# A change to a kernel

A Trainium2 kernel in raw Bass. Each change is traced through the code before it is run; then its result is given, and at the end why.

## The inputs

From the reference program:

~~~python
kernel_name = 'mk_audio_tower_d1_tok_audfeat512_r4_9cf363'
~~~

The reference program's inputs, by name, type and shape:

~~~text
x: float32 [64, 750, 2]
L0_tok_W: float32 [256, 128]
L0_tok_b: float32 [128]
L0_tok_gamma: float32 [128]
L0_tok_beta: float32 [128]
L0_attn_in_proj_w: float32 [384, 128]
L0_attn_in_proj_b: float32 [384]
L0_attn_out_proj_w: float32 [128, 128]
L0_attn_out_proj_b: float32 [128]
L0_attn_t: float32 [8]
L0_ffn_router_w: float32 [16, 128]
L0_ffn_gate_w: float32 [16, 128, 256]
L0_ffn_up_w: float32 [16, 128, 256]
L0_ffn_down_w: float32 [16, 256, 128]
~~~

## The kernel

This version passes the check below. Parts that the changes do not touch are left out, as marked.

~~~python
from contextlib import ExitStack
import numpy as np
import concourse.bass as bass
from concourse import mybir
F32 = mybir.dt.float32
U32 = mybir.dt.uint32
I32 = mybir.dt.int32
ALU = mybir.AluOpType
ACT = mybir.ActivationFunctionType
AX_X = mybir.AxisListType.X
P = 128
B = 64
S = 10
T = S // 2
D = 128
H = 8
DH = D // H
E = 16
F = 256
TOPK = 2
TOK = B * S
CHUNKS = S + 1
WROW = 2 * F + F
MAXB = TOK // P
NOV = (TOK * TOPK - E) // P
# ... lines 26 to 33 stand in the diff
FAR = -1e30
C_ID = 0
C_TRI = C_ID + P
C_ONE = C_TRI + P
C_HEAD = C_ONE + P
C_IOTA = C_HEAD + (2 * S - 1) * H
C_EBASE = C_IOTA + E
C_PAR = C_EBASE + TOPK * E
C_DIST = C_PAR + P
C_HALF = C_DIST + T * S
C_THR = C_HALF + T
C_BLK = C_THR + MAXB - 1
C_DST = C_BLK + NOV
C_TOK = C_DST + TOPK * T
C_WQKV = C_TOK + T
C_WOUT = C_WQKV + 3 * D
# ... lines 50 to 52 left out
C_END = C_BQKV + 3
def constants():
    p = np.arange(P)
    c = np.zeros((P, C_WQKV), np.float32)
    c[:, C_ID:C_ID + P] = np.eye(P)
    c[:, C_TRI:C_TRI + P] = p[:, None] < p[None, :]
# ... lines 59 to 65 stand in the diff
    c[:, C_HALF:C_HALF + T] = -0.5
    c[:, C_THR:C_THR + MAXB - 1] = P * np.arange(1, MAXB)
    c[:, C_BLK:C_BLK + NOV] = np.arange(NOV)
# ... lines 69 to 72 left out
def audio_tower(nc, first, rows_d, gb, t_head, table, toks, expert_w, out):
    with ExitStack() as ctx:
        def sb(name, shape, dt=F32):
            return ctx.enter_context(nc.sbuf_tensor(name, shape, dt))
        def sem(name):
            return ctx.enter_context(nc.semaphore(name))
        ps = ctx.enter_context(nc.psum_tensor("ps", [P, 8, 512], F32))
# ... lines 80 to 87 left out
        cst = sb("cst", [P, C_END])
        expW = sb("expW", [P, E * WROW])
# ... lines 90 to 99 left out
        hb = sb("hb", [P, T, D])
# ... lines 101 to 111 left out
        prod = sb("prod", [P, T, S * P])
        sT = sb("sT", [S * H, T, P])
        mx = sb("mx", [P, 2, H])
        den = sb("den", [P, 2, H])
        rden = sb("rden", [P, 2, H])
# ... lines 117 to 123 stand in the diff
        oh = sb("oh", [P, T, TOPK, E])
        count0 = sb("count0", [1, E])
        chosen = sb("chosen", [1, E])
# ... lines 127 to 129 left out
        spick = sb("spick", [P, T, TOPK, TOPK, E])
        slot = sb("slot", [P, T, TOPK], U32)
        ovm = sb("ovm", [1, E, MAXB - 1])
        nov = sb("nov", [1, E])
        novi = sb("novi", [1, E])
        eom = sb("eom", [1, NOV, E])
        eov = sb("eov", [1, NOV, E])
        eof = sb("eof", [1, NOV])
        eof2 = sb("eof2", [1, NOV])
        eob = sb("eob", [1, NOV])
        eor = sb("eor", [1, NOV])
# ... lines 141 to 161 stand in the diff
        in_ln = sem("in_ln")
        in_head = sem("in_head")
        in_table = sem("in_table")
        in_expert = sem("in_expert")
# ... lines 166 to 168 left out
        s_blank = sem("s_blank")
# ... lines 170 to 196 left out
        a_ps = sem("a_ps")
# ... lines 198 to 204 stand in the diff
        wrc_ps = sem("wrc_ps")
# ... lines 206 to 214 left out
        cnt_ps = sem("cnt_ps")
# ... lines 216 to 235 stand in the diff
        yt_ready = sem("yt_ready")
        comb_ps = sem("comb_ps")
        yb_in = [sem(f"yb_in{n}") for n in range(2)]
        fin_ready = sem("fin_ready")
        s_out = sem("s_out")
        ident = cst[:, C_ID:C_ID + P]
        outW = cst[:, C_WOUT:C_WOUT + D]
        routeW = cst[:, C_WROUTE:C_WROUTE + E]
        KEYS, VALUES, QUERIES = 0, 2, 6
# ... lines 245 to 256 stand in the diff
                query.rearrange("p (r b) -> p r b", r=2).unsqueeze(1).broadcast_to([P, b - a, 2, B]),
                kT[:, a * B:b * B].rearrange("p (k b) -> p k b", k=b - a).unsqueeze(2)
                .broadcast_to([P, b - a, 2, B]), ALU.mult)
# ... lines 260 to 271 left out
        def stream_ps(t):
# ... lines 273 to 281 stand in the diff
            sp.dma_start(xw[:, :], first).then_inc(in_first, 16)
            sp.dma_start(headT[:, :], t_head.partition_broadcast(2)).then_inc(in_head, 16)
            sp.wait_ge(s_blank, 2)
            sp.wait_ge(in_table, 16)
# ... lines 286 to 313 stand in the diff
            with sp.If(n_over > 1):
                with sp.Fori(1, NOV) as i:
# ... lines 316 to 331 stand in the diff
                nc.gpsimd.tensor_tensor(rstd[:, a:b], mve[:, a:b], cst[:, C_HALF + a:C_HALF + b],
# ... lines 333 to 337 left out
            nc.gpsimd.tensor_tensor(hb[:, :, :], h[:, :, :], gbo[:, 2, :].unsqueeze(1).broadcast_to([P, T, D]),
                                    ALU.add).then_inc(hb_ready, 1)
# ... lines 340 to 344 left out
            for t in range(T):
                pool.wait_ge(x2_ready, t + 1)
                nc.gpsimd.tensor_copy(pay[:, 1, t, 0:D], pay[:, 0, t, 0:D]).then_inc(twin_ready, 1)
                pool.wait_ge(w_ready, t + 1)
                pool.wait_ge(slot_ready, t + 1)
                for j in range(TOPK):
# ... lines 351 to 372 stand in the diff
            act.dma_start(tokB[0:1, :], rows_d).then_inc(in_rows, 16)
            act.dma_start(gbo[:, :, :].rearrange("p a d -> p (a d)"), gb.partition_broadcast(P)).then_inc(in_ln, 16)
            act.dma_start(cst[:, :], table).then_inc(in_table, 16)
# ... lines 376 to 381 left out
            nc.scalar.copy(wrc[:, :], ps[:, IDLE, 2 * P:2 * P + E]).then_inc(wrc_ready, 1)
            act.wait_ge(wor_ps, 1)
            nc.scalar.copy(wor[:, :], ps[:, IDLE, 3 * P:3 * P + E]).then_inc(wor_ready, 1)
            for t in range(0, T, 2):
                act.wait_ge(xnT_ps, t + 1)
                nc.scalar.copy(*twice(t)).then_inc(xnT_even, 1)
            act.wait_ge(qk_ps, 1)
            nc.scalar.activation(kT[:, :], ps[:, KEYS:KEYS + 2, :].rearrange("p a b -> p (a b)")[:, 0:TOK],
                                 ACT.Identity, bias=cst[:, C_BQKV + 1:C_BQKV + 2]).then_inc(k_ready, 1)
# ... lines 391 to 405 left out
            def take_residual():
                act.wait_ge(hbT_ps, 1)
                nc.scalar.copy(hbT[:, 0:4, :].rearrange("p t b -> p (t b)"), ps[:, HEADS[0], :])
                nc.scalar.copy(hbT[:, 4, :], ps[:, HEADS[1], 2 * P:3 * P]).then_inc(hbT_ready, 1)
            def normalised(t):
# ... lines 411 to 421 left out
                nc.scalar.activation(pay[:, 0, t, 0:D], stream_ps(t), ACT.Identity,
# ... lines 423 to 429 stand in the diff
                nc.scalar.activation(pay[:, 1, t, D + 1:D + 2], ed[:, t:t + 1], ACT.Copy,
                                     scale=pay[:, 0, t, D + 1:D + 2]).then_inc(w_ready, 1)
# ... lines 432 to 449 left out
            normalised(3)
# ... lines 451 to 491 stand in the diff
            def mark(ins):
                count[0] += 1
                ins.then_inc(dv, 1)
                return count[0]
            def need(step):
                dve.wait_ge(dv, step)
            nc.vector.memset(tokB[:, :], 0.0).then_inc(tokB_clear, 1)
# ... lines 499 to 505 stand in the diff
                    dve.wait_ge(proj_ps, t + 1)
                    got = mark(nc.vector.bn_stats(stats[:, t, :], ps[:, t, 0:D]))
# ... lines 508 to 514 left out
                nc.vector.tensor_scalar(mve[:, a:b], mv[:, a:b, 1], EPS_TOK, None, ALU.add).then_inc(var_ready, 1)
# ... lines 516 to 554 left out
            need(mark(nc.vector.tensor_tensor(
                bias[:, :, :].rearrange("r t (k h) -> r (t k) h", h=H),
# ... lines 557 to 563 stand in the diff
            def multiply(i, a, b):
                products(nc.vector, i, ps[:, QUERIES, i * P:(i + 1) * P], a, b).then_inc(prod_first, 1)
            def minus_max(i):
# ... lines 567 to 570 left out
                nc.vector.tensor_tensor(s, s, mx[:, b, :].unsqueeze(1).broadcast_to([P, S, H]),
                                        ALU.subtract).then_inc(sub_ready, 1)
# ... lines 573 to 589 left out
            def route(i):
# ... lines 591 to 595 left out
                nc.vector.tensor_tensor(
                    oh[:, i, :, :], cst[:, C_IOTA:C_IOTA + E].unsqueeze(1).broadcast_to([P, TOPK, E]),
                    topi[:, i, 0:TOPK].unsqueeze(2).broadcast_to([P, TOPK, E]), ALU.is_equal).then_inc(oh_ready, 1)
                nc.vector.tensor_tensor(gap[:, i:i + 1], top[:, i, 1:2], top[:, i, 0:1], ALU.subtract)
            def slots(t):
# ... lines 601 to 603 left out
                need(mark(nc.vector.tensor_tensor(
                    spick[:, t, :, :, :], oh[:, t, :, :].unsqueeze(2).broadcast_to([P, TOPK, TOPK, E]),
                    rank.unsqueeze(1).broadcast_to([P, TOPK, TOPK, E]), ALU.mult)))
# ... lines 607 to 612 stand in the diff
            minus_max(0)
# ... lines 614 to 625 left out
            weigh(3)
# ... lines 627 to 731 stand in the diff
            def keep_clock(n, bank=IDLE):
                for _ in range(n):
                    mm(ps[:, bank, 0:P], zeros[:, :], zeros[:, :], start=True, stop=True)
# ... lines 735 to 739 left out
            for t in range(T):
                mm(ps[:, t, 0:D], ones[:, :], tokB[:, 0:D], start=True, stop=False)
                for c in range(2):
                    a = (2 * t + c) * B
                    last = mm(ps[:, t, 0:D], xT[:, a:a + P], tokW[:, c, :], start=False, stop=(c == 1))
                last.then_inc(proj_ps, 1)
# ... lines 746 to 771 left out
            for k in range(S):
                last = values(k)
            last.then_inc(v_ps, 1)
            def scores(i, first=0, end=S):
# ... lines 776 to 786 left out
                for k in range(first, end):
# ... lines 788 to 790 left out
                    last = mm(o, cst[:, w:w + S * H], prod[:, i, k * P:(k + 1) * P], start=False, stop=(k == S - 1))
                if end == S:
                    last.then_inc(sT_ps, 1)
            def scores_T(i):
                pe.wait_ge(sT_ready, i + 1)
                nc.tensor.transpose(ps[:, SCORES[i], 0:S * H], sT[:, i, :],
                                    cst[0:S * H, C_ID:C_ID + S * H]).then_inc(scores_ps, 1)
            def residual_T():
                pe.wait_ge(q_ready, 1)
                pe.wait_ge(hb_ready, 1)
# ... lines 801 to 812 stand in the diff
                last.then_inc(o_ps, 1)
            def logits(i):
                mm(logits_ps(i), hbT[:, i, :], wrc[:, :], start=True, stop=False)
                pe.wait_ge(oT_ready, i + 1)
                mm(logits_ps(i), oT[:, i, :], wor[:, :], start=False, stop=True).then_inc(lg_ps, 1)
            def project(i):
                mm(stream_ps(i), ident, hb[:, i, :], start=True, stop=False)
                mm(stream_ps(i), oT[:, i, :], outW, start=False, stop=True).then_inc(a_ps, 1)
            def ranks(i):
                if i >= 1:
                    pe.wait_ge(slot_ready, i)
# ... lines 824 to 858 left out
            sum_keys(3)
# ... lines 860 to 947 stand in the diff
           L0_attn_out_proj_w, L0_attn_out_proj_b, L0_attn_t, L0_ffn_router_w, L0_ffn_gate_w,
           L0_ffn_up_w, L0_ffn_down_w):
    import numpy as _np
# ... lines 951 to 961 left out
    data = {
        "first": _np.concatenate([x_t, tok_w], axis=1),
        "rows": _np.concatenate([_np.asarray(L0_tok_b), inb[:D]]).reshape(1, 2 * D),
        "gb": _np.concatenate([_np.asarray(v) for v in (L0_tok_gamma, L0_tok_beta, L0_attn_out_proj_b)]),
        "t_head": _np.asarray(L0_attn_t),
# ... lines 967 to 973 stand in the diff
    arrays, args = {}, []
    for name in _ARGS:
        v = a(data[name])
        arrays[name + "_dram"] = v
        args.append(nc.dram_tensor(name + "_dram", v.shape, _mybir.dt.from_np(v.dtype), kind="ExternalInput").ap())
# ... lines 979 to 982 left out
~~~

## The check

Each version is built for the chip and then run in the instruction-level simulator with its race detector on. The run must end, and the outputs must be finite and agree with the reference within bounds. A version can fail by a data race, a semaphore race, a deadlock, NaN or inf, wrong values, a read of memory that it has not written, or a refusal by the build. The simulator fills memory that was never written with NaN and refuses most reads of bytes that still belong to an earlier tile.

## Change 1, to the kernel above

~~~diff
--- before.py
+++ after.py
@@ -26,8 +26,9 @@
 BLK = E + 1
 ROWS = E * TOK
 ROW = D + 3
-TAIL = 4
-NBUF = 4
+TAIL = 5
+SENT = BLK - TAIL
+NEAR = 4
 FILL = 10
 EPS_TOK = 1e-3
 EPS_LN = 1e-5
@@ -59,7 +60,7 @@
     c[:, C_ONE:C_ONE + P] = 1.0
     c[:, C_HEAD + (S - 1) * H:C_HEAD + S * H] = (p[:, None] // DH == np.arange(H)[None, :]) * DH ** -0.5
     c[:, C_IOTA:C_IOTA + E] = np.arange(E)
-    c[0, C_EBASE:C_EBASE + E] = np.arange(E) * TOK
+    c[0, C_EBASE:C_EBASE + E] = np.arange(E) * TOK + 1
     c[0:2, C_PAR:C_PAR + P] = np.arange(2)[:, None] == p[None, :] // B
     q = 2 * np.arange(T)[None, :, None] + np.arange(2)[:, None, None]
     c[0:2, C_DIST:C_DIST + T * S] = (-(q - np.arange(S)[None, None, :]) ** 2.0).reshape(2, T * S)
@@ -117,7 +118,6 @@
         v = sb("v", [P, S * D])
         prodv = sb("prodv", [P, 3, S * D])
         oT = sb("oT", [P, T, P])
-        h2 = sb("h2", [P, T, D])
         pay = sb("pay", [P, TOPK, T, ROW])
         top = sb("top", [P, T, 8])
         topi = sb("topi", [P, T, 8], U32)
@@ -141,21 +141,22 @@
         eor2 = sb("eor2", [1, NOV])
         ctl = sb("ctl", [1, 1 + 2 * NOV], I32)
         blank = sb("blank", [P, FILL, ROW])
-        xs = sb("xs", [P, NBUF, ROW])
-        meta = sb("meta", [P, BLK + NOV, 3])
-        xsT = sb("xsT", [P, NBUF, P])
-        sg = sb("sg", [P, NBUF, F])
-        hid = sb("hid", [P, 2, F])
-        hidT = sb("hidT", [P, 2, 2, P])
-        ys = sb("ys", [P, NBUF, D])
-        yi = sb("yi", [P, NBUF], U32)
+        pose = sb("pose", [P, T, NEAR])
+        near = prod[:, 0:2, :].rearrange("p t c -> p (t c)").rearrange("p (t c) -> p t c", t=T)
+        xs = sb("xs", [P, BLK, ROW])
+        xsT = sb("xsT", [P, NEAR, P])
+        sg = sb("sg", [P, 3, F])
+        hidT = sb("hidT", [P, 3, F])
+        expO = sb("expO", [P, WROW])
+        ys = sb("ys", [P, SENT, D])
         yb = sb("yb", [P, T, TOPK, D])
-        iota = sb("iota", [P, TOK])
-        comb = sb("comb", [P, TAIL, TOK])
+        iota = sb("iota", [P, TOK + NEAR * P])
+        comb = prod[:, 2:T, :].rearrange("p t c -> p (t c)")[:, 0:TAIL * TOK].rearrange("p (n c) -> p n c", n=TAIL)
         yt = sb("yt", [P, TAIL, D])
         acc = sb("acc", [P, T, D])
         fin = sb("fin", [P, T, D])
-        disp = nc.dram_tensor("disp", [ROWS, ROW], F32).ap()
+        sent = nc.dram_tensor("sent", [ROWS + P, ROW], F32).ap()
+        disp = sent[1:1 + ROWS, :]
         ybuf = nc.dram_tensor("ybuf", [TOPK * TOK, D], F32).ap()
         in_first = sem("in_first")
         in_rows = sem("in_rows")
@@ -198,7 +199,6 @@
         al = sem("al")
         stats_ready = sem("stats_ready")
         x2_ready = sem("x2_ready")
-        h2_ready = sem("h2_ready")
         hbT_ps = sem("hbT_ps")
         hbT_ready = sem("hbT_ready")
         rs_ready = sem("rs_ready")
@@ -216,20 +216,23 @@
         slot_ready = sem("slot_ready")
         ctl_ready = sem("ctl_ready")
         s_disp = sem("s_disp")
-        xs_in = [sem(f"xs_in{u}") for u in range(NBUF)]
+        pose_ready = sem("pose_ready")
+        near_pool = sem("near_pool")
+        near_dve = sem("near_dve")
+        xg_ps = sem("xg_ps")
+        xg_ready = sem("xg_ready")
+        meta_in = sem("meta_in")
+        xs_in = [sem(f"xs_in{e}") for e in range(NEAR, BLK)]
+        over_in = sem("over_in")
         xs_over = sem("xs_over")
-        xs_used = sem("xs_used")
         xsT_ps = sem("xsT_ps")
         xsT_ready = sem("xsT_ready")
         g_ps = sem("g_ps")
         sg_ready = sem("sg_ready")
         hid_ready = sem("hid_ready")
-        hidT_ps = sem("hidT_ps")
-        hidT_ready = sem("hidT_ready")
         y_ps = sem("y_ps")
         y_ready = sem("y_ready")
-        y_taken = sem("y_taken")
-        y_out = [sem(f"y_out{u}") for u in range(NBUF)]
+        y_out = sem("y_out")
         in_toks = sem("in_toks")
         y_clear = sem("y_clear")
         comb_ready = sem("comb_ready")
@@ -245,12 +248,12 @@
         SCORES = (5, 0, 4, 3, 6)
         HEADS, ROUTE = (1, 7), 2
         IDLE = 5
-        FREED = 6
         ON_DVE = 3
-        GATE, ROWS_T, HID_T, RESULT = (0, 1, 3, 4), 5, 6, (7, 2)
-        FIRST_ROWS = (5, 6, 7)
+        ON_POOL = 3
+        NEAR_ROWS = 5
+        COMBINED = (0, 4)
+        GATE, ROWS_T, RESULT = (3, 6, 7), 2, (1, 5)
         HALVES = ((0, 3), (3, T))
-        SENT_Y = BLK - TAIL
         def products(engine, i, query, a=0, b=S):
             return engine.tensor_tensor(
                 prod[:, i, a * P:b * P].rearrange("p (k r b) -> p k r b", k=b - a, r=2),
@@ -273,9 +276,24 @@
             return ps[:, HEADS[t % 2], P:P + D]
         def ranks_ps():
             return ps[:, ROUTE, 0:TOPK * E]
-        OVER_ROWS = 3
         def combined(t):
-            return ps[:, (1, 5)[t // 4], (t % 4) * D:(t % 4 + 1) * D]
+            n = int(t >= HALVES[1][0])
+            c = (t - HALVES[n][0]) * D
+            return ps[:, COMBINED[n], c:c + D]
+        def base_matmuls(t):
+            nc.tensor.matmul(combined(t), ident, hb[:, t, :], start=t in (HALVES[0][0], HALVES[1][0]), stop=False,
+                             skip_group_check=True)
+            nc.tensor.matmul(combined(t), oT[:, t, :], outW, start=False, stop=True, skip_group_check=True)
+        def near_slots(engine, t, a=0, b=NEAR):
+            return engine.tensor_tensor(
+                near[:, t, a * P:b * P].rearrange("p (e s) -> p e s", s=P),
+                iota[:, TOK + a * P:TOK + b * P].rearrange("p (e s) -> p e s", s=P),
+                pose[:, t, a:b].unsqueeze(2).broadcast_to([P, b - a, P]), ALU.is_equal)
+        def landed(engine, e):
+            if e < NEAR:
+                engine.wait_ge(meta_in, 16)
+            else:
+                engine.wait_ge(xs_in[e - NEAR], 16)
         block = ctx.enter_context(nc.Block())
         @block.sync
         def _(sp):
@@ -286,28 +304,28 @@
             sp.dma_start(disp.rearrange("(p n r) c -> p n (r c)", p=P, r=FILL),
                          blank[:, :, :].rearrange("p r c -> p (r c)").unsqueeze(1)
                          .broadcast_to([P, ROWS // P // FILL, FILL * ROW])).then_inc(s_filled, 16)
-            for g in range(0, E, NBUF):
-                sp.dma_start(expW[:, g * WROW:(g + NBUF) * WROW],
-                             expert_w[:, g * WROW:(g + NBUF) * WROW]).then_inc(in_expert, 16)
+            for g in range(0, E, 4):
+                sp.dma_start(expW[:, g * WROW:(g + 4) * WROW],
+                             expert_w[:, g * WROW:(g + 4) * WROW]).then_inc(in_expert, 16)
             sp.dma_start(iota[:, :], toks.partition_broadcast(P)).then_inc(in_toks, 16)
             sp.wait_ge(zeros_set, 1)
             sp.dma_start(ybuf.rearrange("(p n) c -> p n c", p=P),
                          zeros[:, :].unsqueeze(1).broadcast_to([P, TOPK * T, D])).then_inc(y_clear, 16)
             sp.wait_ge(s_disp, 16 * T * TOPK)
-            for u in range(NBUF):
-                sp.dma_start(xs[:, u, :], disp[u * TOK:u * TOK + P, :]).then_inc(xs_in[u], 16)
-            with sp.Fori(1, E // NBUF) as g:
-                for u in range(NBUF):
-                    row = sp.snap((g * NBUF + u) * TOK)
-                    sp.wait_ge(xs_used, g * NBUF + (u - NBUF + 1))
-                    sp.dma_start(xs[:, u, :], disp[bass.ds(row, P), :]).then_inc(xs_in[u], 16)
+            def rows_in(e):
+                sp.dma_start(xs[:, e, :], disp[e * TOK:e * TOK + P, :]).then_inc(xs_in[e - NEAR], 16)
+            rows_in(NEAR)
+            sp.dma_start(xs[:, 0:NEAR, D:ROW], disp.rearrange("(e r) c -> r e c", e=E)[0:P, 0:NEAR, D:ROW]
+                         ).then_inc(meta_in, 16)
+            for e in range(NEAR + 1, E):
+                rows_in(e)
             sp.wait_ge(ctl_ready, 1)
             n_over = sp.value_load(ctl[0:1, 0:1], min_val=0, max_val=NOV)
+            weights = sp.value_load(ctl[0:1, 1:2], min_val=0, max_val=E - 1) * WROW
             row = sp.value_load(ctl[0:1, 1 + NOV:2 + NOV], min_val=0, max_val=ROWS // P - 1) * P
-            sp.wait_ge(xs_used, E - NBUF + 1)
-            sp.dma_start(xs[:, 0, :], disp[bass.ds(row, P), :]).then_inc(xs_in[0], 16)
-            for u in range(NBUF):
-                sp.wait_ge(y_out[u], 16 * (SENT_Y // NBUF + (u < SENT_Y % NBUF)))
+            sp.dma_start(xs[:, E, :], disp[bass.ds(row, P), :]).then_inc(xs_in[E - NEAR], 16)
+            sp.dma_start(expO[:, :], expert_w[:, bass.ds(weights, WROW)]).then_inc(over_in, 16)
+            sp.wait_ge(y_out, 16 * SENT)
             yv = ybuf.rearrange("(p t j) c -> p t j c", p=P, j=TOPK)
             for n, (a, b) in enumerate(HALVES):
                 sp.dma_start(yb[:, a:b, :, :], yv[:, a:b, :, :]).then_inc(yb_in[n], 16)
@@ -316,16 +334,21 @@
                     with sp.If(i < n_over):
                         row = sp.snap(sp.value_load(ctl[0:1, bass.ds(i + (1 + NOV), 1)],
                                                     min_val=0, max_val=ROWS // P - 1) * P)
-                        sp.wait_ge(comb_ps, i + (TAIL - 1))
+                        weights = sp.snap(sp.value_load(ctl[0:1, bass.ds(i + 1, 1)],
+                                                        min_val=0, max_val=E - 1) * WROW)
+                        sp.wait_ge(comb_ps, 2 * i + 2 * (TAIL - 1))
                         sp.dma_start(xs[:, 0, :], disp[bass.ds(row, P), :]).then_inc(xs_over, 16)
-            sp.wait_ge(fin_ready, 1)
-            sp.dma_start(out.rearrange("b (t r) d -> r b t d", r=2)[0], fin[0:B, :, :]).then_inc(s_out, 16)
-            sp.wait_ge(s_out, 16 * 2)
+                        sp.dma_start(expO[:, :], expert_w[:, bass.ds(weights, WROW)]).then_inc(xs_over, 16)
+            for n, (a, b) in enumerate(HALVES):
+                sp.wait_ge(fin_ready, n + 1)
+                sp.dma_start(out.rearrange("b (t r) d -> r b t d", r=2)[0, :, a:b, :], fin[0:B, a:b, :]
+                             ).then_inc(s_out, 16)
+            sp.wait_ge(s_out, 16 * 4)
         @block.gpsimd
         def _(pool):
             nc.gpsimd.memset(blank[:, :, :], 0.0).then_inc(s_blank, 1)
             pool.wait_ge(s_blank, 1)
-            nc.gpsimd.memset(blank[:, :, D:ROW], float(4 * TOPK * TOK)).then_inc(s_blank, 1)
+            nc.gpsimd.memset(blank[:, :, D:ROW].bitcast(U32), 4 * TOPK * TOK).then_inc(s_blank, 1)
             pool.wait_ge(in_table, 16)
             def power(n, a, b):
                 pool.wait_ge(var_ready, n)
@@ -351,22 +374,19 @@
                     if j == 1:
                         pool.wait_ge(twin_ready, t + 1)
                     nc.gpsimd.indirect_dma_start(
-                        out=disp, out_offset=bass.IndirectOffsetOnAxis(ap=slot[:, t, j:j + 1], axis=0),
+                        out=sent, out_offset=bass.IndirectOffsetOnAxis(ap=slot[:, t, j:j + 1], axis=0),
                         in_=pay[:, j, t, :], in_offset=None).then_inc(s_disp, 16)
-            def scatter(u, done):
+                if t < ON_POOL:
+                    pool.wait_ge(in_toks, 16)
+                    pool.wait_ge(pose_ready, t + 1)
+                    near_slots(nc.gpsimd, t).then_inc(near_pool, 1)
+            pool.wait_ge(y_clear, 16)
+            for e in range(SENT):
+                pool.wait_ge(y_ready, e + 1)
                 nc.gpsimd.indirect_dma_start(
-                    out=ybuf, out_offset=bass.IndirectOffsetOnAxis(ap=yi[:, u:u + 1], axis=0),
-                    in_=ys[:, u, :], in_offset=None, bounds_check=TOPK * TOK - 1,
-                    oob_is_err=False).then_inc(done, 16)
-            pool.wait_ge(y_clear, 16)
-            with pool.Fori(0, SENT_Y // NBUF) as g:
-                for u in range(NBUF):
-                    pool.wait_ge(y_ready, g * NBUF + (u + 1))
-                    pool.sem_inc(y_taken, 1)
-                    scatter(u, y_out[u])
-            for e in range(SENT_Y // NBUF * NBUF, SENT_Y):
-                pool.wait_ge(y_ready, e + 1)
-                scatter(e % NBUF, y_out[e % NBUF])
+                    out=ybuf, out_offset=bass.IndirectOffsetOnAxis(ap=xs[:, e, D:D + 1].bitcast(U32), axis=0),
+                    in_=ys[:, e, :], in_offset=None, bounds_check=TOPK * TOK - 1,
+                    oob_is_err=False).then_inc(y_out, 16)
         @block.scalar
         def _(act):
             act.wait_ge(tokB_clear, 1)
@@ -423,7 +443,6 @@
                                      bias=nmr[:, t:t + 1], scale=rstd[:, t:t + 1]).then_inc(x2_ready, 1)
                 act.wait_ge(al, 6 * t + 4)
                 nc.scalar.activation(ed1[:, t:t + 1], ed[:, t:t + 1], ACT.Ln, bias=ones[:, 0:1]).then_inc(al, 1)
-                nc.scalar.copy(h2[:, t, :], stream_ps(t)).then_inc(h2_ready, 1)
                 act.wait_ge(al, 6 * t + 5)
                 nc.scalar.activation(pay[:, 0, t, D + 1:D + 2], ed1[:, t:t + 1], ACT.Exp, scale=-1.0).then_inc(al, 1)
                 act.wait_ge(al, 6 * t + 6)
@@ -451,41 +470,36 @@
             take_heads(4)
             normalised(4)
             nc.scalar.activation(actw[:, :], ones[0:1, 0:1], ACT.Silu)
-            def take_rows(b, src, e, bank=ROWS_T):
-                act.wait_ge(xsT_ps, e + 1)
-                nc.scalar.copy(xsT[:, b, :], ps[:, bank, 0:P]).then_inc(xsT_ready, 1)
-                nc.scalar.copy(meta[:, bass.ds(e, 1), :].rearrange("p a c -> p (a c)"),
-                               xs[:, src, D:ROW]).then_inc(xs_used, 1)
+            def take_rows(e):
+                act.wait_ge(xsT_ps, e - NEAR + 1)
+                nc.scalar.copy(xsT[:, e % NEAR, :], ps[:, ROWS_T, 0:P]).then_inc(xsT_ready, 1)
             def silu(b, e):
                 act.wait_ge(g_ps, e + 1)
                 nc.scalar.activation(sg[:, b, :], ps[:, GATE[b], 0:F], ACT.Silu).then_inc(sg_ready, 1)
             def take_result(b, n, e):
                 act.wait_ge(y_ps, e + 1)
                 nc.scalar.copy(yt[:, n, :], ps[:, RESULT[b], 0:D]).then_inc(yt_ready, 1)
-            AHEAD = 3
-            for e in range(AHEAD):
-                take_rows(e, e, e, FIRST_ROWS[e])
-            with act.Fori(0, E // NBUF - 1) as g:
-                for u in range(NBUF):
-                    silu(u, g * NBUF + u)
-                    take_rows((u + AHEAD) % NBUF, (u + AHEAD) % NBUF, g * NBUF + (u + AHEAD))
-            for e in range(E - NBUF, BLK):
-                silu(e % NBUF, e)
-                if e + AHEAD < BLK:
-                    take_rows((e + AHEAD) % NBUF, (e + AHEAD) % NBUF, e + AHEAD)
-                if e - 2 >= SENT_Y:
-                    take_result(e % 2, e - 2 - SENT_Y, e - 2)
-            for e in range(BLK - 2, BLK):
-                take_result(e % 2, e - SENT_Y, e)
+            for e in range(2):
+                silu(e, e)
+            for e in range(BLK):
+                if e + 2 < BLK:
+                    silu((e + 2) % 3, e + 2)
+                if e >= SENT:
+                    take_result(e % 2, e - SENT, e)
+                if e + NEAR < BLK:
+                    take_rows(e + NEAR)
             n_over = act.value_load(ctl[0:1, 0:1], min_val=0, max_val=NOV)
             with act.If(n_over > 1):
                 with act.Fori(1, NOV) as i:
                     with act.If(i < n_over):
-                        take_rows(0, 0, i + E, OVER_ROWS)
+                        act.wait_ge(xsT_ps, i + (BLK - NEAR))
+                        nc.scalar.copy(xsT[:, 0, :], ps[:, ROWS_T, 0:P]).then_inc(xsT_ready, 1)
                         silu(0, i + E)
                         take_result(0, 0, i + E)
-            act.wait_ge(fin_ready, 1)
-            act.dma_start(out.rearrange("b (t r) d -> r b t d", r=2)[1], fin[B:P, :, :]).then_inc(s_out, 16)
+            for n, (a, b) in enumerate(HALVES):
+                act.wait_ge(fin_ready, n + 1)
+                act.dma_start(out.rearrange("b (t r) d -> r b t d", r=2)[1, :, a:b, :], fin[B:P, a:b, :]
+                              ).then_inc(s_out, 16)
         @block.vector
         def _(dve):
             count = [0]
@@ -499,7 +513,7 @@
             nc.vector.memset(zeros[:, :], 0.0).then_inc(zeros_set, 1)
             nc.vector.memset(eps[:, :], EPS_LN)
             nc.vector.memset(ones[:, :], 1.0).then_inc(ones_set, 1)
-            nc.vector.memset(ctl[:, :], 0).then_inc(hid_ready, 1)
+            nc.vector.memset(ctl[:, :], 0)
             dve.wait_ge(in_ln, 16)
             def centre(n, a, b):
                 for t in range(a, b):
@@ -557,7 +571,7 @@
                 cst[0:2, C_DIST:C_DIST + T * S].unsqueeze(2).broadcast_to([2, T * S, H]),
                 sig[:, 3, :].unsqueeze(1).broadcast_to([2, T * S, H]), ALU.mult)))
             nc.vector.tensor_scalar(bias[:, :, :], bias[:, :, :], FAR, None, ALU.max).then_inc(bias_ready, 1)
-            nc.vector.tensor_copy(pay[:, :, :, D], cst[:, C_DST:C_TOK].rearrange("p (j t) -> p j t", j=TOPK))
+            nc.vector.tensor_copy(pay[:, :, :, D].bitcast(U32), cst[:, C_DST:C_TOK].rearrange("p (j t) -> p j t", j=TOPK))
             nc.vector.tensor_copy(pay[:, :, :, D + 2], cst[:, C_TOK:C_WQKV].unsqueeze(1).broadcast_to([P, TOPK, T]))
             dve.wait_ge(qk_ps, 2)
             dve.wait_ge(k_ready, 1)
@@ -607,6 +621,9 @@
                 with nc.allow_low_precision(reason="row numbers: whole, below 2**24, so exact in fp32 and uint32"):
                     nc.vector.tensor_reduce(slot[:, t, :], spick[:, t, :, :, :].rearrange("p j i e -> p j (i e)"),
                                             AX_X, ALU.add).then_inc(slot_ready, 1)
+            def place(t):
+                nc.vector.tensor_reduce(pose[:, t, :], spick[:, t, :, :, 0:NEAR].rearrange("p j i e -> p e (j i)"),
+                                        AX_X, ALU.add).then_inc(pose_ready, 1)
             for i in range(ON_DVE):
                 multiply(i, 0, S // 2)
                 multiply(i, S // 2, S)
@@ -627,105 +644,109 @@
             route(1)
             stream_stats(1)
             slots(0)
+            place(0)
             minus_max(4)
             softmax(4)
             weigh(4)
             route(2)
             stream_stats(2)
             slots(1)
+            place(1)
             route(3)
             stream_stats(3)
             slots(2)
+            place(2)
             slots(3)
+            place(3)
+            dve.wait_ge(pose_ready, 4)
+            dve.wait_ge(in_toks, 16)
+            near_slots(nc.vector, 3).then_inc(near_dve, 1)
             route(4)
             stream_stats(4)
             slots(4)
-            dve.wait_ge(cnt_ps, 1)
-            cnt = ps[0:1, ROUTE, P:P + TOPK * E]
-            need(mark(nc.vector.tensor_copy(count0[:, :], cnt[:, 0:E])))
-            need(mark(nc.vector.tensor_tensor(chosen[:, :], count0[:, :], cnt[:, E:TOPK * E], ALU.add)))
-            need(mark(nc.vector.tensor_tensor(ovm[:, :, :], chosen[:, :].unsqueeze(2).broadcast_to([1, E, MAXB - 1]),
-                                              cst[0:1, C_THR:C_BLK].unsqueeze(1).broadcast_to([1, E, MAXB - 1]),
-                                              ALU.is_gt)))
-            need(mark(nc.vector.tensor_reduce(nov[:, :], ovm[:, :, :], AX_X, ALU.add)))
-            need(mark(nc.vector.tensor_tensor_scan(novi[:, :], cst[0:1, C_ONE:C_ONE + E], nov[:, :], 0.0,
-                                                   ALU.mult, ALU.add)))
-            mark(nc.vector.tensor_copy(ctl[0:1, 0:1], novi[0:1, E - 1:E]))
-            need(mark(nc.vector.tensor_tensor(
-                eom[:, :, :], novi[0:1, :].unsqueeze(1).broadcast_to([1, NOV, E]),
-                cst[0:1, C_BLK:C_BLK + NOV].unsqueeze(2).broadcast_to([1, NOV, E]), ALU.is_le)))
-            mark(nc.vector.tensor_tensor(eov[:, :, :], eom[:, :, :], nov[0:1, :].unsqueeze(1)
-                                         .broadcast_to([1, NOV, E]), ALU.mult))
-            need(mark(nc.vector.tensor_reduce(eof[:, :], eom[:, :, :], AX_X, ALU.add)))
-            mark(nc.vector.tensor_reduce(eob[:, :], eov[:, :, :], AX_X, ALU.add))
-            need(mark(nc.vector.tensor_scalar(eof2[:, :], eof[:, :], float(E - 1), None, ALU.min)))
-            mark(nc.vector.tensor_copy(ctl[0:1, 1:1 + NOV], eof2[:, :]))
-            need(mark(nc.vector.scalar_tensor_tensor(eor[:, :], eof2[:, :], float(MAXB), cst[0:1, C_BLK:C_BLK + NOV],
-                                                     ALU.mult, ALU.add)))
-            need(mark(nc.vector.tensor_tensor(eor2[:, :], eor[:, :], eob[:, :], ALU.subtract)))
-            need(mark(nc.vector.tensor_scalar(eor[:, :], eor2[:, :], 1.0, float(ROWS // P - 1), ALU.add, ALU.min)))
-            need(mark(nc.vector.tensor_copy(ctl[0:1, 1 + NOV:], eor[:, :])))
-            nc.vector.sem_inc(ctl_ready, 1)
+            place(4)
+            dve.wait_ge(pose_ready, 5)
+            near_slots(nc.vector, 4, 0, 1).then_inc(near_dve, 1)
+            near_slots(nc.vector, 4, 1, NEAR).then_inc(near_dve, 1)
+            dve.wait_ge(xg_ps, 1)
+            nc.vector.tensor_copy(xsT[:, 0, :], ps[:, NEAR_ROWS, 0:P]).then_inc(xg_ready, 1)
+            dve.wait_ge(xg_ps, 2)
+            nc.vector.tensor_copy(xsT[:, 1:NEAR, :].rearrange("p e s -> p (e s)"),
+                                  ps[:, NEAR_ROWS, P:NEAR * P]).then_inc(xg_ready, 1)
+            def count_over():
+                dve.wait_ge(cnt_ps, 1)
+                cnt = ps[0:1, ROUTE, P:P + TOPK * E]
+                need(mark(nc.vector.tensor_copy(count0[:, :], cnt[:, 0:E])))
+                need(mark(nc.vector.tensor_tensor(chosen[:, :], count0[:, :], cnt[:, E:TOPK * E], ALU.add)))
+                need(mark(nc.vector.tensor_tensor(ovm[:, :, :], chosen[:, :].unsqueeze(2).broadcast_to([1, E, MAXB - 1]),
+                                                  cst[0:1, C_THR:C_BLK].unsqueeze(1).broadcast_to([1, E, MAXB - 1]),
+                                                  ALU.is_gt)))
+                need(mark(nc.vector.tensor_reduce(nov[:, :], ovm[:, :, :], AX_X, ALU.add)))
+                need(mark(nc.vector.tensor_tensor_scan(novi[:, :], cst[0:1, C_ONE:C_ONE + E], nov[:, :], 0.0,
+                                                       ALU.mult, ALU.add)))
+            def owners():
+                mark(nc.vector.tensor_copy(ctl[0:1, 0:1], novi[0:1, E - 1:E]))
+                need(mark(nc.vector.tensor_tensor(
+                    eom[:, :, :], novi[0:1, :].unsqueeze(1).broadcast_to([1, NOV, E]),
+                    cst[0:1, C_BLK:C_BLK + NOV].unsqueeze(2).broadcast_to([1, NOV, E]), ALU.is_le)))
+                mark(nc.vector.tensor_tensor(eov[:, :, :], eom[:, :, :], nov[0:1, :].unsqueeze(1)
+                                             .broadcast_to([1, NOV, E]), ALU.mult))
+                need(mark(nc.vector.tensor_reduce(eof[:, :], eom[:, :, :], AX_X, ALU.add)))
+            def over_rows():
+                mark(nc.vector.tensor_reduce(eob[:, :], eov[:, :, :], AX_X, ALU.add))
+                need(mark(nc.vector.tensor_scalar(eof2[:, :], eof[:, :], float(E - 1), None, ALU.min)))
+                mark(nc.vector.tensor_copy(ctl[0:1, 1:1 + NOV], eof2[:, :]))
+                need(mark(nc.vector.scalar_tensor_tensor(eor[:, :], eof2[:, :], float(MAXB), cst[0:1, C_BLK:C_BLK + NOV],
+                                                         ALU.mult, ALU.add)))
+                need(mark(nc.vector.tensor_tensor(eor2[:, :], eor[:, :], eob[:, :], ALU.subtract)))
+                need(mark(nc.vector.tensor_scalar(eor[:, :], eor2[:, :], 1.0, float(ROWS // P - 1), ALU.add, ALU.min)))
+                need(mark(nc.vector.tensor_copy(ctl[0:1, 1 + NOV:], eor[:, :])))
+                nc.vector.sem_inc(ctl_ready, 1)
             def gated(b, e):
                 dve.wait_ge(sg_ready, e + 1)
-                nc.vector.tensor_tensor(hid[:, b % 2, :], sg[:, b, :], ps[:, GATE[b], F:2 * F],
+                nc.vector.tensor_tensor(hidT[:, b, :], sg[:, b, :], ps[:, GATE[b], F:2 * F],
                                         ALU.mult).then_inc(hid_ready, 1)
-            def take_hidden(b, e):
-                dve.wait_ge(hidT_ps, e + 1)
-                nc.vector.tensor_copy(hidT[:, b, :, :].rearrange("p c s -> p (c s)"),
-                                      ps[:, HID_T, 0:F]).then_inc(hidT_ready, 1)
-            def result(b, u, e):
+            def result(e):
+                landed(dve, e)
                 dve.wait_ge(y_ps, e + 1)
-                nc.vector.tensor_copy(yi[:, u:u + 1], meta[:, bass.ds(e, 1), 0:1].rearrange("p a c -> p (a c)"))
-                nc.vector.tensor_scalar(ys[:, u, :], ps[:, RESULT[b], 0:D],
-                                        meta[:, bass.ds(e, 1), 1:2].rearrange("p a c -> p (a c)"), None,
+                nc.vector.tensor_scalar(ys[:, e, :], ps[:, RESULT[e % 2], 0:D], xs[:, e, D + 1:D + 2], None,
                                         ALU.mult).then_inc(y_ready, 1)
+            def spread(n, e):
+                nc.vector.tensor_scalar(comb[:, n, :], iota[:, 0:TOK], xs[:, e, D + 2:D + 3], xs[:, e, D + 1:D + 2],
+                                        ALU.is_equal, ALU.mult).then_inc(comb_ready, 1)
+            count_over()
             gated(0, 0)
-            for e in range(NBUF + 1):
-                gated((e + 1) % NBUF, e + 1)
-                take_hidden(e % 2, e)
-                if e >= 1:
-                    result((e - 1) % 2, (e - 1) % NBUF, e - 1)
-            def spread(n, e):
-                dve.wait_ge(xs_used, e + 1)
-                dve.wait_ge(in_toks, 16)
-                m = meta[:, bass.ds(e, 1), :].rearrange("p a c -> p (a c)")
-                nc.vector.tensor_scalar(comb[:, n, :], iota[:, :], m[:, 2:3], m[:, 1:2],
-                                        ALU.is_equal, ALU.mult).then_inc(comb_ready, 1)
-            def later(k, e):
-                if not (isinstance(e, int) and e + 1 >= BLK):
-                    gated((k + 2) % NBUF, e + 1)
-                take_hidden((k + 1) % 2, e)
-                if isinstance(e, int) and e - 1 >= SENT_Y:
-                    spread(e - 1 - SENT_Y, e - 1)
-                    return
-                dve.wait_ge(y_out[k], (e - (k + 1)) * (16 // NBUF))
-                result(k % 2, k, e - 1)
-            with dve.Fori(1, E // NBUF - 1) as g:
-                for k in range(NBUF):
-                    later(k, g * NBUF + (k + 1))
-            for k in range(NBUF):
-                later(k, E - NBUF + 1 + k)
-            spread(E - SENT_Y, E)
-            dve.wait_ge(h2_ready, T)
-            for n, (a, b) in enumerate(HALVES):
-                dve.wait_ge(yb_in[n], 16)
-                need(mark(nc.vector.tensor_tensor(acc[:, a:b, :], h2[:, a:b, :], yb[:, a:b, 0, :], ALU.add)))
-                summed = mark(nc.vector.tensor_tensor(acc[:, a:b, :], acc[:, a:b, :], yb[:, a:b, 1, :], ALU.add))
-            dve.wait_ge(comb_ps, TAIL)
+            owners()
+            gated(1, 1)
+            over_rows()
+            for e in range(BLK):
+                if e + 2 < BLK:
+                    gated((e + 2) % 3, e + 2)
+                if e < SENT:
+                    result(e)
+                if 0 <= e - 5 < TAIL:
+                    landed(dve, SENT + e - 5)
+                    spread(e - 5, SENT + e - 5)
             n_over = dve.value_load(ctl[0:1, 0:1], min_val=0, max_val=NOV)
             with dve.If(n_over > 1):
                 with dve.Fori(1, NOV) as i:
                     with dve.If(i < n_over):
                         gated(0, i + E)
-                        take_hidden(0, i + E)
-                        spread(0, i + E)
-                        dve.wait_ge(comb_ps, i + TAIL)
+                        dve.wait_ge(xs_over, i * 32)
+                        spread(0, 0)
+                        dve.wait_ge(comb_ps, 2 * i + 2 * TAIL)
                         nc.vector.tensor_copy(ctl[0:1, 1:2], ctl[0:1, 1:2])
-            need(summed)
-            nc.vector.tensor_tensor(fin[:, 0:4, :], acc[:, 0:4, :],
-                                    ps[:, 1, :].rearrange("p (t d) -> p t d", t=4), ALU.add)
-            nc.vector.tensor_tensor(fin[:, 4, :], acc[:, 4, :], combined(4), ALU.add).then_inc(fin_ready, 1)
+            added = []
+            for n, (a, b) in enumerate(HALVES):
+                dve.wait_ge(yb_in[n], 16)
+                added.append(mark(nc.vector.tensor_tensor(acc[:, a:b, :], yb[:, a:b, 0, :], yb[:, a:b, 1, :],
+                                                          ALU.add)))
+            for n, (a, b) in enumerate(HALVES):
+                dve.wait_ge(comb_ps, 2 * (TAIL - 1) + n + 1)
+                need(added[n])
+                nc.vector.tensor_tensor(fin[:, a:b, :], acc[:, a:b, :],
+                                        ps[:, COMBINED[n], 0:(b - a) * D].rearrange("p (t d) -> p t d", d=D),
+                                        ALU.add).then_inc(fin_ready, 1)
         @block.tensor
         def _(pe):
             mm = nc.tensor.matmul
@@ -801,12 +822,20 @@
                 for t in range(4):
                     nc.tensor.transpose(ps[:, HEADS[0], t * P:(t + 1) * P], hb[:, t, :], ident)
                 nc.tensor.transpose(ps[:, HEADS[1], 2 * P:3 * P], hb[:, 4, :], ident).then_inc(hbT_ps, 1)
+            def gather(t, a=0, b=NEAR):
+                pe.wait_ge(x2_ready, t + 1)
+                if t < ON_POOL:
+                    pe.wait_ge(near_pool, t + 1)
+                else:
+                    pe.wait_ge(near_dve, t - ON_POOL + 1 + int(t == T - 1 and a > 0))
+                return mm(ps[:, NEAR_ROWS, a * P:b * P], pay[:, 0, t, 0:D], near[:, t, a * P:b * P],
+                          start=(t == 0), stop=(t == T - 1), skip_group_check=True)
             def sum_keys(i):
                 pe.wait_ge(wv_ready, i + 1)
                 if i < 2:
                     pe.wait_ge(hbT_ready, 1)
                 else:
-                    pe.wait_ge(h2_ready, i - 1)
+                    pe.wait_ge(x2_ready, i - 1)
                 for k in range(S):
                     last = mm(ps[:, HEADS[i % 2], 0:P], prodv[:, i % 3, k * P:(k + 1) * P], ident,
                               is_transpose=True, start=(k == 0), stop=(k == S - 1))
@@ -860,88 +889,89 @@
             logits(3)
             project(3)
             ranks(2)
+            for t in range(*HALVES[0]):
+                base_matmuls(t)
+            gather(0)
             sum_keys(4)
             ranks(3)
             logits(4)
             project(4)
+            gather(1)
+            gather(2)
             ranks(4)
-            pe.wait_ge(slot_ready, T)
+            for t in range(*HALVES[1]):
+                base_matmuls(t)
+            gather(3)
+            gather(4, 0, 1).then_inc(xg_ps, 1)
+            gather(4, 1, NEAR).then_inc(xg_ps, 1)
             for t in range(T):
                 last = mm(ps[:, ROUTE, P:P + TOPK * E], cst[:, C_ONE:C_ONE + P],
                           oh[:, t, :, :].rearrange("p j e -> p (j e)"), start=(t == 0), stop=(t == T - 1))
             last.then_inc(cnt_ps, 1)
-            keep_clock(16, FREED)
-            pe.wait_ge(h2_ready, T)
-            pe.wait_ge(in_expert, 16 * (E // NBUF))
-            def rows_T(src, e, landed, count, bank=ROWS_T):
-                pe.wait_ge(landed, count)
-                nc.tensor.transpose(ps[:, bank, 0:P], xs[:, src, 0:D], ident).then_inc(xsT_ps, 1)
-            def gate_up(b, e, w):
-                pe.wait_ge(xsT_ready, e + 1)
-                mm(ps[:, GATE[b], :], xsT[:, b, :], expW[:, bass.ds(w * WROW, 2 * F)],
-                   start=True, stop=True).then_inc(g_ps, 1)
-            def hidden_T(b, e):
-                pe.wait_ge(hid_ready, e + 2)
+            pe.wait_ge(in_expert, 16 * 4)
+            def gate_up(b, r, w):
+                for c in range(4):
+                    last = mm(ps[:, GATE[b], c * P:(c + 1) * P], w[:, c * P:(c + 1) * P], xsT[:, r, :],
+                              start=True, stop=True)
+                last.then_inc(g_ps, 1)
+            def down(b, r, w, e):
+                pe.wait_ge(hid_ready, e + 1)
                 for c in range(2):
-                    last = nc.tensor.transpose(ps[:, HID_T, c * P:(c + 1) * P],
-                                               hid[:, b, c * P:(c + 1) * P], ident)
-                last.then_inc(hidT_ps, 1)
-            def down(b, e, w):
-                pe.wait_ge(hidT_ready, e + 1)
-                for c in range(2):
-                    last = mm(ps[:, RESULT[b], 0:D], hidT[:, b, c, :],
-                              expW[:, bass.ds(w * WROW + (2 * F + c * D), D)], start=(c == 0), stop=(c == 1))
+                    last = mm(ps[:, RESULT[r], 0:D], hidT[:, b, c * P:(c + 1) * P],
+                              w[:, 2 * F + c * D:2 * F + (c + 1) * D], start=(c == 0), stop=(c == 1))
                 last.then_inc(y_ps, 1)
-            def combine(n, made, first=False):
+            def weights(e):
+                return expW[:, e * WROW:(e + 1) * WROW] if e < E else expO[:, :]
+            def block_gate_up(e):
+                if e < NEAR:
+                    pe.wait_ge(xg_ready, min(e, 1) + 1)
+                else:
+                    pe.wait_ge(xsT_ready, e - NEAR + 1)
+                if e == E:
+                    pe.wait_ge(over_in, 16)
+                gate_up(e % 3, e % NEAR, weights(e))
+            def block_down(e):
+                if 2 <= e < SENT + 2:
+                    pe.wait_ge(y_ready, e - 1)
+                elif e >= 2:
+                    pe.wait_ge(yt_ready, e - 1 - SENT)
+                if e == 1:
+                    pe.wait_ge(xg_ready, 2)
+                down(e % 3, e % 2, weights(e), e)
+            def rows_T(e):
+                if e > NEAR:
+                    pe.wait_ge(xsT_ready, e - NEAR)
+                landed(pe, e)
+                nc.tensor.transpose(ps[:, ROWS_T, 0:P], xs[:, e, 0:D], ident).then_inc(xsT_ps, 1)
+            def combine(n, made):
                 pe.wait_ge(yt_ready, made)
                 pe.wait_ge(comb_ready, made)
                 for t in range(T):
-                    last = mm(combined(t), comb[:, n, t * P:(t + 1) * P], yt[:, n, :], start=first and t % 4 == 0,
+                    last = mm(combined(t), comb[:, n, t * P:(t + 1) * P], yt[:, n, :], start=False,
                               stop=True, skip_group_check=True)
-                last.then_inc(comb_ps, 1)
-            def step(r, e):
-                in_loop = not isinstance(e, int)
-                n = r + 3
-                if in_loop or e + 3 < BLK:
-                    pe.wait_ge(xsT_ready, e + 3)
-                    rows_T(n % NBUF, e + 3, xs_in[n % NBUF], (e - r) * (16 // NBUF) + 16 * (n // NBUF + 1))
-                if in_loop or e + 2 < BLK:
-                    if in_loop or e >= 1:
-                        pe.wait_ge(hid_ready, e)
-                    gate_up((r + 2) % NBUF, e + 2, e + 2 if in_loop or e + 2 < E else owner0)
-                if in_loop or e >= 1:
-                    pe.wait_ge(hidT_ready, e)
-                hidden_T(r % 2, e)
-                if in_loop or e >= 1:
-                    down((r + 1) % 2, e - 1, e - 1)
-            rows_T(0, 0, xs_in[0], 16, FIRST_ROWS[0])
-            rows_T(1, 1, xs_in[1], 16, FIRST_ROWS[1])
-            gate_up(0, 0, 0)
-            rows_T(2, 2, xs_in[2], 16, FIRST_ROWS[2])
-            gate_up(1, 1, 1)
-            step(0, 0)
-            with pe.Fori(0, E // NBUF - 1) as g:
-                for k in range(NBUF):
-                    step(k + 1, g * NBUF + (k + 1))
-            step((E - 3) % NBUF, E - 3)
+                    if t + 1 in (HALVES[0][1], HALVES[1][1]):
+                        last.then_inc(comb_ps, 1)
+            block_gate_up(0)
+            block_gate_up(1)
+            for e in range(BLK):
+                if e + 2 < BLK:
+                    block_gate_up(e + 2)
+                block_down(e)
+                if e + NEAR < BLK:
+                    rows_T(e + NEAR)
+                if e - 1 >= SENT:
+                    combine(e - 1 - SENT, e - SENT)
+            combine(TAIL - 1, TAIL)
             pe.wait_ge(ctl_ready, 1)
             n_over = pe.value_load(ctl[0:1, 0:1], min_val=0, max_val=NOV)
-            owner0 = pe.value_load(ctl[0:1, 1:2], min_val=0, max_val=E - 1)
-            for e in range(E - 2, BLK):
-                step(e % NBUF, e)
-                if e - 2 >= SENT_Y:
-                    combine(e - 2 - SENT_Y, e - 1 - SENT_Y, e - 2 == SENT_Y)
-            down(0, E, owner0)
-            for n in range(TAIL - 2, TAIL):
-                combine(n, n + 1)
             with pe.If(n_over > 1):
                 with pe.Fori(1, NOV) as i:
                     with pe.If(i < n_over):
-                        owner = pe.value_load(ctl[0:1, bass.ds(i + 1, 1)], min_val=0, max_val=E - 1)
-                        rows_T(0, i + E, xs_over, i * 16, OVER_ROWS)
-                        gate_up(0, i + E, owner)
-                        hidden_T(0, i + E)
-                        down(0, i + E, owner)
+                        pe.wait_ge(xs_over, i * 32)
+                        nc.tensor.transpose(ps[:, ROWS_T, 0:P], xs[:, 0, 0:D], ident).then_inc(xsT_ps, 1)
+                        pe.wait_ge(xsT_ready, i + (BLK - NEAR))
+                        gate_up(0, 0, expO)
+                        down(0, 0, expO, i + E)
                         combine(0, i + TAIL)
 _ARGS = ["first", "rows", "gb", "t_head", "table", "toks", "expert_w"]
 def kernel(x, L0_tok_W, L0_tok_b, L0_tok_gamma, L0_tok_beta, L0_attn_in_proj_w, L0_attn_in_proj_b,
@@ -967,7 +997,8 @@
         "table": _np.concatenate([constants(), _np.asarray(L0_attn_in_proj_w).T, _np.asarray(L0_attn_out_proj_w).T,
                                   _np.asarray(L0_ffn_router_w).T, _np.asarray(L0_attn_out_proj_w),
                                   inb.reshape(3, D).T], axis=1),
-        "toks": _np.arange(TOK, dtype=_np.float32),
+        "toks": _np.concatenate([_np.arange(TOK), (_np.arange(NEAR)[:, None] * TOK + _np.arange(P)[None, :] + 1).ravel()]
+                                ).astype(_np.float32),
         "expert_w": _np.concatenate(ex, axis=2).reshape(P, E * WROW),
     }
     nc = _bacc.Bacc("TRN2", target_bir_lowering=False, num_devices=1)
~~~

### Trace

1. Hunks in order.
 - Constants: TAIL 5, SENT = 17-5 = 12, NEAR 4; the EBASE row gains +1.
 - SBUF: h2, meta, hid, yi go. xs becomes [P,17,131]. pose and expO are new. near and comb become views of prod. iota is 1152 wide.
 - DRAM: `sent` has ROWS+P rows; `disp = sent[1:1+ROWS, :]`.
 - Semaphores: h2_ready, hidT_*, xs_used, y_taken go; pose_ready, near_pool, near_dve, xg_ps, xg_ready, meta_in, over_in and xs_in[13] come.
 - Banks: COMBINED (0,4), GATE (3,6,7), ROWS_T 2, RESULT (1,5), NEAR_ROWS 5.
 - SP: static loads, weights into expO, output in two halves.
 - Pool: U32 blank, scatter to `sent`, near_slots for t<3, static y scatter.
 - ACT: h2 copy removed, static silu/take_rows.
 - DVE: place, near_slots, two xsT copies from bank 5, new block loop, halved final sum.
 - PE: base_matmuls, gather, transposed gate_up, static blocks, combine.
 - Host: toks gains 512 values.

2. Row numbers. spick[j,i,e] = oh[j,e]*rank[i,e], and the base sits in rank row 0 only, so slot = e*640+rank+1. A scatter into `sent` at that row is disp row e*640+rank. pose sums the same products for e<4: the slot if chosen, else 0. iota[640+e*128+s] is e*640+s+1, never 0, so an unchosen expert never matches. A rank of 128 or more also matches nothing in its block. The largest slot is 10240, inside 10368 rows. Values agree.

3. Views. near takes prod[:,0:2] = 2560 floats = 5*512. comb takes 3200 of the 3840 floats in prod[:,2:5]. Could near(0) overwrite prod while scores read it? pose_ready 1 follows slots(0), which reads ranks that PE issues after the early scores. comb is first written at e=5, behind xg_ps and y_ps, after all PE scores. Closed. Space: growth is 80+6812+3072+4096+2048+512 = 16620 B against 15176 B removed; small.

4. Blank and dst as integers. `pay[:, :, :, D].bitcast(U32)` and the blank's 5120 give the scatter an integer index; 5120 exceeds the bound 1279 and is skipped. A blank row's weight is a denormal bit pattern, near zero, and its row data is zero, so spread adds nothing material. No NaN.

5. gate_up. w chunk [D,128] as stationary and xsT [D,slots] as moving give [f,slots]; c=0,1 fill columns 0:256 and c=2,3 fill 256:512. Each is its own start/stop, so clearing the bits of the bank harms no sum. hidT then serves directly as lhsT in down. Values agree.

6. Ring reuse. gate_up(e+2) at trip e reuses the bank of e-1; down(e-1) already waited `hid_ready, e`. Trip 0 uses bank 7 for e=2; stream t=3 was read, since gather(3) waited x2_ready 4. xsT[0] is rewritten after xsT_ps 1, raised by rows_T(4), which PE issues after gate_up(0); matmuls complete in order. rows_T(4) writes bank 2, where DVE reads the counts; down(0) waited hid_ready 1, and gated(0) follows count_over. Last trip: gate_up(16) at e=14 needs xsT_ready 13, given at ACT e=12. Closed.

7. Deadlock? DVE result(e) needs y_ps e+1; down(e) needs y_ready e-1 for 2<=e<14, then yt_ready e-13. At e=14 this is yt_ready 1, raised after y_ps 13. The SP load of block 16 needs ctl_ready, raised by over_rows before the loop. No cycle.

8. Removed wait `pe.wait_ge(slot_ready, T)` before the counts in bank 2. gather(4) waits near_dve 2, issued by DVE after slots(4) and place(4), so the read of ranks is over. Removed h2_ready waits: x2_ready marks the last printed read of stream_ps. Closed.

9. Combined banks. base_matmuls starts bank 0 at t=0 and bank 4 at t=3; the others find cleared bits and overwrite, then accumulate. combine uses start=False and adds. DVE reads bank 0 on comb_ps 9 while PE may still write bank 4: different banks. Closed.

10. Bank 5, the gather. PE lines: `gather(4, 0, 1).then_inc(xg_ps, 1)`, then `gather(4, 1, NEAR).then_inc(xg_ps, 1)`. DVE: `dve.wait_ge(xg_ps, 1)`, then `tensor_copy(xsT[:, 0, :], ps[:, NEAR_ROWS, 0:P])`. Is the second matmul held until that copy ends? Its only waits are x2_ready 5 and near_dve 3. near_dve 3 comes from `near_slots(nc.vector, 4, 1, NEAR)`, issued by DVE before the copy. No wait on xg_ready stands before gather(4,1,4); the first on PE is in block_gate_up(0).

11. Timing at that place. PE finishes gather(4,0,1) and raises xg_ps 1. DVE completes the second near_slots (near_dve 3) and goes straight to the copy of columns 0:128. PE, released by the same near_dve 3, writes columns 128:512 of bank 5 over all 128 partitions. Both are released by DVE reaching the same point, so overlap is the natural schedule. The columns are disjoint, so no byte races. The Trainium skill's PSUM page states that a TensorE write and a VectorE read in one bank and quadrant collide at any columns and must be guarded by bank.

12. Does the kernel elsewhere guard disjoint columns of one bank? The old counts in bank 2 (columns 128:160) waited slot_ready 5 though ranks occupy 0:32, and sum_keys into HEADS 0:P waits for the readers of P:2P. Both are bank-level guards, and the halved final sum uses two banks. Only the split copy from bank 5 lacks one. The second copy waits xg_ps 2; the next write to bank 5 is down(1), behind `xg_ready, 2`, so that one is clean.

13. Remaining: over_in gates expO for e=16. In the overflow loop SP waits comb_ps 2i+8 before overwriting xs[0] and expO, so the previous block's use is over. fin halves wait comb_ps 9 and 10. No fault there.

14. Weighing. Values, counts and reuse all close. The one unordered pair is the PE write of gather(4,1,4) against the DVE read of bank 5 columns 0:128, a PSUM bank conflict. Whether the detector checks by bank or by byte is the main uncertainty; the forecast is a bank conflict.

Verdict before the run: it fails with a data race (chance of passing: 40 in 100).

### Result

The version was refused by the build.

~~~text
AssertionError: tensor_tensor on nc.gpsimd: is_equal with in0 dt.float32, in1 dt.float32 and out dt.float32 has no Pool-engine datapath: with a floating-point out the Pool engine runs only pow, or add, subtract and mult on floating-point inputs (neuron-cc: NCC_IBIR766 "the Pool engine only supports pow/add/subtract/mult for float TensorTensor", or NCC_IXCG966 / NCC_IXCG083 when in0 is a 32- or 64-bit integer); use nc.vector.tensor_tensor
  line 1011, in kernel: audio_tower(nc, *args, out)
  line 347, in audio_tower: @block.gpsimd
  line 382, in _: near_slots(nc.gpsimd, t).then_inc(near_pool, 1)
  line 288, in near_slots: return engine.tensor_tensor(
~~~

## Trying a fix

The message refuses `near_slots(nc.gpsimd, t)` (its line 382, through line 288): `ALU.is_equal` with in0, in1 and out all float32 has no Pool datapath, which with a floating-point out runs only pow, add, subtract and mult. The change set it off with `if t < ON_POOL:`; no simulation was reached. This repair makes blocks 0 to 2 on the Vector engine. Order binds it: PE's `gather(0)` precedes `ranks(3)`, so block 0 must precede `slots(3)`; `gather(1)` and `gather(2)` precede `ranks(4)`, so blocks 1 and 2 may follow `place(3)`. One count, `near_dve`, then serves 1 to 6. No other printed Pool instruction compares. The patch also closes step 10's bank 5 hazard: `gather(4, 1, NEAR)` must wait for the first copy, `xg_ready` 1.

~~~diff
--- before.py
+++ after.py
@@ -218,5 +218,4 @@
         s_disp = sem("s_disp")
         pose_ready = sem("pose_ready")
-        near_pool = sem("near_pool")
         near_dve = sem("near_dve")
         xg_ps = sem("xg_ps")
@@ -250,5 +249,4 @@
         IDLE = 5
         ON_DVE = 3
-        ON_POOL = 3
         NEAR_ROWS = 5
         COMBINED = (0, 4)
@@ -377,8 +375,4 @@
                         out=sent, out_offset=bass.IndirectOffsetOnAxis(ap=slot[:, t, j:j + 1], axis=0),
                         in_=pay[:, j, t, :], in_offset=None).then_inc(s_disp, 16)
-                if t < ON_POOL:
-                    pool.wait_ge(in_toks, 16)
-                    pool.wait_ge(pose_ready, t + 1)
-                    near_slots(nc.gpsimd, t).then_inc(near_pool, 1)
             pool.wait_ge(y_clear, 16)
             for e in range(SENT):
@@ -649,4 +643,7 @@
             softmax(4)
             weigh(4)
+            dve.wait_ge(in_toks, 16)
+            dve.wait_ge(pose_ready, 1)
+            near_slots(nc.vector, 0).then_inc(near_dve, 1)
             route(2)
             stream_stats(2)
@@ -660,6 +657,6 @@
             place(3)
             dve.wait_ge(pose_ready, 4)
-            dve.wait_ge(in_toks, 16)
-            near_slots(nc.vector, 3).then_inc(near_dve, 1)
+            for t in range(1, 4):
+                near_slots(nc.vector, t).then_inc(near_dve, 1)
             route(4)
             stream_stats(4)
@@ -825,8 +822,5 @@
             def gather(t, a=0, b=NEAR):
                 pe.wait_ge(x2_ready, t + 1)
-                if t < ON_POOL:
-                    pe.wait_ge(near_pool, t + 1)
-                else:
-                    pe.wait_ge(near_dve, t - ON_POOL + 1 + int(t == T - 1 and a > 0))
+                pe.wait_ge(near_dve, t + 1 + int(t == T - 1 and a > 0))
                 return mm(ps[:, NEAR_ROWS, a * P:b * P], pay[:, 0, t, 0:D], near[:, t, a * P:b * P],
                           start=(t == 0), stop=(t == T - 1), skip_group_check=True)
@@ -904,4 +898,5 @@
             gather(3)
             gather(4, 0, 1).then_inc(xg_ps, 1)
+            pe.wait_ge(xg_ready, 1)
             gather(4, 1, NEAR).then_inc(xg_ps, 1)
             for t in range(T):
~~~

The comparison now runs only on the Vector engine, in the form already used for block 3. `near_dve` reaches 1 before `slots(3)`, 4 before `slots(4)` and 6 at the end, so PE's waits close without a cycle; `xg_ready` 1 needs only `xg_ps` 1. The likely left-out waits on `scores_ps` order block 0's write into `prod` after PE's reads. The remaining risk is a second fault in the large change that the refusal hid. Chance of passing: 70 in 100.

The patched version passed the check.

The run confirms that the build accepts the comparison on the Vector engine and that the check passes; it was not run on a chip. The patch cures the refusal, but gives up Pool's share of the comparisons. The added `pe.wait_ge(xg_ready, 1)`, not tested alone, gives up the overlap of `gather(4, 1, NEAR)` with the first copy. That "block 0 must precede `slots(3)`" guesses at a left-out wait on `ranks(3)`.

## Why change 1 failed

The deciding rule is the build's own: an engine accepts only some pairings of operation and dtype, and a refusal comes before any question of order. The earlier kernel made no such comparison on Pool; its printed Pool arithmetic, such as the `ALU.add` into `hb`, stays inside the rule. Every tensor of the comparison is float32 by the default `dt=F32` of `sb(...)`, `near` as a view of `prod`.

On a chip. The build refuses this version, so no program exists and nothing reaches a chip.

The trace in hindsight. No step tested whether the Pool engine can run the new compare. Step 1 records "near_slots for t<3" on Pool, and step 3 takes those lines only as a question of overwriting `prod`; the operation was assumed legal. The printed code showed the engine, the operation and the dtypes. Step 14's forecast of a bank conflict and the verdict of a data race were therefore wrong about the outcome: the build refused the version before the finding of steps 10 to 12 could be tested.

That finding is sound as reasoning from the PSUM page. In the failing version no wait on `xg_ready` stands before `gather(4, 1, NEAR)` while DVE copies columns 0:128 of bank 5. The patched version puts that wait there, so the copy ends before PE writes the bank again. Whether the race detector would have reported the overlap was not run.

Step 3's sums each omit 1024 bytes, the growth of `hidT` and the shrinkage of `sg`. The totals are 17644 and 16200, and the net of 1444 bytes is unchanged.

To carry over. When a change passes an engine as a parameter or moves an elementwise op to `nc.gpsimd`, check the ALU operation together with the input and output dtypes against what Pool accepts, before looking at ordering. A float32 `is_equal` tensor_tensor is refused there.
